# A change to a kernel

A Trainium2 kernel in Tile for eight cores. Each change is traced through the code before it is run; then its result is given, and at the end why.

## The inputs

From the reference program:

~~~python
kernel_name = 'mk_conv_attn_hybrid_d2_conv_nhwc768_r4_7e7bc7'
~~~

The reference program's inputs, by name, type and shape, before any split over the cores:

~~~text
x: bfloat16 [8, 32, 32, 192]
L0_conv_qkv_w: bfloat16 [192, 576]
L0_conv_qkv_b: bfloat16 [576]
L0_conv_proj_w: bfloat16 [192, 192]
L0_conv_proj_b: bfloat16 [192]
L0_conv_rel_pos_h: bfloat16 [63, 16]
L0_conv_rel_pos_w: bfloat16 [63, 16]
L1_attn_Wq: bfloat16 [192, 192]
L1_attn_bq: bfloat16 [192]
L1_attn_Wk: bfloat16 [192, 192]
L1_attn_bk: bfloat16 [192]
L1_attn_Wv: bfloat16 [192, 192]
L1_attn_bv: bfloat16 [192]
L1_ffn_W1: bfloat16 [16, 192, 192]
L1_ffn_b1: bfloat16 [16, 192]
L1_ffn_W2: bfloat16 [16, 192, 192]
L1_ffn_b2: bfloat16 [16, 192]
L1_ffn_Wg: bfloat16 [16, 192]
L1_ffn_bg: bfloat16 [16]
~~~

## The kernel

This version passes the check below. Parts that the changes do not touch are left out, as marked.

~~~python
import ml_dtypes
import numpy as np
from contextlib import ExitStack
import concourse.bass as bass
from concourse import mybir
from concourse.kernels.custom_comms.mesh import tile_mesh_allgather_device
BF = mybir.dt.bfloat16
F32 = mybir.dt.float32
U32 = mybir.dt.uint32
ACTF = mybir.ActivationFunctionType
OP = mybir.AluOpType
def input_shard_spec():
    return {"x": (("core_a", "core_b", "hbm"), None, None, None)}
def consts_np():
    c = {}
    c["ident"] = np.eye(128)
    oha = np.zeros((128, 8, 128))
    for kt in range(8):
        for q in range(128):
            m = (q % 4) * 4 + kt % 4
            for j in range(4):
                oha[32 * j + 16 + m, kt, q] = 1.0
# ... lines 23 to 52 left out
GROUP = [list(range(8))]
R_LO, R_HI = 1e-30, 1e25
def kernel(tc, ins, outs):
    nc = tc.nc
    V, S, G, T, SY = nc.vector, nc.scalar, nc.gpsimd, nc.tensor, nc.sync
# ... lines 58 to 60 left out
    with ExitStack() as es:
        cp = es.enter_context(tc.sbuf_pool(name="const", bufs=1))
        big = es.enter_context(tc.sbuf_pool(name="big", bufs=1))
        wk = es.enter_context(tc.sbuf_pool(name="work", bufs=2))
        pp = es.enter_context(tc.sbuf_pool(name="pp", bufs=8))
        up = es.enter_context(tc.psum_pool(name="up", bufs=1))
        mp = es.enter_context(tc.psum_pool(name="mp", bufs=2))
        dp = es.enter_context(tc.tile_pool(name="dp", bufs=1, space=bass.MemoryType.DRAM))
        def sb(name, shape, dt=BF, tag=None):
            return big.tile(shape, dt, name=name, tag=tag or name)
        ph = {"on": True, "n": 0}
        def mtile(shape, dt, name):
            ph["n"] += 1
            if ph["on"] and ph["n"] % 3 == 0:
                return scp.tile(shape, dt, tag="m3", name=name)
            return mp.tile(shape, dt, tag="m", name=name)
        def m32(name="m"):
            return mtile([128, 512], F32, name)
        def m16(name="mb"):
            return mtile([128, 1024], BF, name)
        ses = es.enter_context(ExitStack())
        scp = ses.enter_context(tc.psum_pool(name="scp", bufs=1))
        mses = es.enter_context(ExitStack())
        mses.enter_context(tc.manual_schedule(engines={mybir.EngineType.PE}))
        xsb = sb("xsb", [128, 8, 192])
        xv = x[0].rearrange("h w c -> (h w) c").rearrange("(p t) c -> p t c", p=128)
        def const(name, shape):
            arr = cnp[name].astype(ml_dtypes.bfloat16)
            d = nc.inline_tensor(arr, name="c_" + name)
            t = cp.tile(shape, BF, name="k_" + name)
            return d, t
# ... lines 92 to 112 left out
        gmA = cp.tile([128, 192], F32, name="gmA")
        gmB = cp.tile([64, 192], F32, name="gmB")
# ... lines 115 to 121 left out
        eps5 = cp.tile([128, 1], F32, name="eps5")
        V.memset(eps5[:], 1e-5)
        wtmp = cp.tile([128, 1], F32, name="wtmp")
        S.preload_act_table_set("natural_log_exp_and_others")
        S.activation(wtmp[:], eps5[:], ACTF.Exp)
        ZZ = sb("ZZ", [128, 12288], tag="Z")
        ZA = ZZ[:, 0:8192].rearrange("p (a b c d e) -> p a b c d e", a=8, b=4, c=2, d=4)
        ZB = ZZ[:, 8192:12288].rearrange("p (a b c) -> p a b c", a=32, b=4)
        V.memset(ZZ[:, 8192:12288].bitcast(U32), 0)
        V.memset(ZZ[:, 0:4096].bitcast(U32), 0)
        def pad_alloc(name):
            pa = sb(name + "pA", [128, 3, 4, 32])
            pb = sb(name + "pB", [65, 3, 4, 32])
            G.memset(pa[:].rearrange("p g j c -> p (g j c)").bitcast(U32), 0)
            G.memset(pb[:].rearrange("p g j c -> p (g j c)").bitcast(U32), 0)
            return pa, pb
        def pad_fill(p, a, b, off):
            G.tensor_copy(p[0][:, :, :, 0:16], a[:, off:off + 192].rearrange("p (g j c) -> p g j c", g=3, j=4))
            G.tensor_copy(p[1][:, :, :, 0:16], b[:, off:off + 192].rearrange("p (g j c) -> p g j c", g=3, j=4))
# ... lines 141 to 143 left out
        mhalf = cp.tile([128, 8], F32, name="mhalf")
# ... lines 145 to 152 left out
        KV = sb("KV", [128, 6144], tag="X1")
# ... lines 154 to 161 left out
        ones1 = cp.tile([1, 128], BF, name="ones1")
        G.memset(ones1[:], 1.0)
        px = scp.tile([128, 1024], F32, tag="sc3", name="px")
        xTA = px[:, 0:512].bitcast(BF)
        xTB = px[:, 512:1024].bitcast(BF)
        for tt in range(8):
            T.transpose(xTA[:, tt * 128:(tt + 1) * 128], xsb[:, tt, 0:128], ident[:])
        for tt in range(8):
            T.transpose(xTB[0:64, tt * 128:(tt + 1) * 128], xsb[:, tt, 128:192], ident[:])
        def fill_rel():
            zc = sb("zc", [128, 2048], tag="X2")
            mh = scp.tile([128, 1024], F32, tag="sc2", name="mh")
# ... lines 174 to 191 left out
        stA = wk.tile([128, 2, 6], F32, tag="gst", name="gstA")
        stB = wk.tile([128, 2, 6], F32, tag="gst", name="gstB")
        gs = wk.tile([128, 4], F32, tag="gs", name="gs")
        for h in range(2):
            V.bn_stats(stA[:, h, :], xTA[:, h * 512:h * 512 + 512])
        mvA = wk.tile([128, 2], F32, tag="gmv", name="mvA")
# ... lines 198 to 200 left out
        mvB = wk.tile([128, 2], F32, tag="gmv", name="mvB")
# ... lines 202 to 206 left out
        gps = up.tile([128, 512], F32, tag="u", name="gps")
        T.matmul(gps[:, 0:2], lhsT=gmA[:, 0:128], rhs=gs[:, 0:2], start=True, stop=False)
        T.matmul(gps[:, 0:2], lhsT=gmB[:, 0:128], rhs=gs[0:64, 2:4], start=False, stop=True)
        T.matmul(gps[0:64, 4:6], lhsT=gmA[:, 128:192], rhs=gs[:, 0:2], start=True, stop=False)
        T.matmul(gps[0:64, 4:6], lhsT=gmB[:, 128:192], rhs=gs[0:64, 2:4], start=False, stop=True)
        def norm_coef(n, ps, nm):
            g = wk.tile([128, 2], F32, tag="ngg", name="ngg" + nm)
            V.tensor_copy(g[0:n, :], ps)
            var = wk.tile([128, 1], F32, tag="ngv", name="ngv" + nm)
            V.scalar_tensor_tensor(var[0:n, :], g[0:n, 0:1], g[0:n, 0:1], g[0:n, 1:2], OP.mult, OP.subtract)
            lv = wk.tile([128, 1], F32, tag="ngl", name="ngl" + nm)
            S.activation(lv[0:n, :], var[0:n, :], ACTF.Ln, scale=-1.0, bias=eps5[0:n, :])
            rs = wk.tile([128, 1], F32, tag="ngr", name="ngr" + nm)
            S.activation(rs[0:n, :], lv[0:n, :], ACTF.Exp, scale=-0.5)
            nb = wk.tile([128, 1], F32, tag="ngb", name="ngb" + nm)
            V.scalar_tensor_tensor(nb[0:n, :], g[0:n, 0:1], -1.0, rs[0:n, :], OP.mult, OP.mult)
            return rs, nb
        wm = scp.tile([128, 1024], F32, tag="sc2", name="wm")
        def keep_warm(n, dst=None):
            d = wm if dst is None else dst
            for i in range(n):
                T.matmul(d[:, 0:512], lhsT=ident[:], rhs=w1A[:, 0:512], start=True, stop=True)
        keep_warm(12)
        rsA, nbA = norm_coef(128, gps[:, 0:2], "A")
        rsB, nbB = norm_coef(64, gps[0:64, 4:6], "B")
        for h in range(2):
            c = slice(h * 512, h * 512 + 512)
            V.tensor_scalar(xnA[:, c], xTA[:, c], rsA[:], nbA[:], OP.mult, OP.add)
            S.activation(xnB[0:64, c], xTB[0:64, c], ACTF.Identity, scale=rsB[0:64, :], bias=nbB[0:64, :])
        def q_alloc(nm):
            return [[[sb("%s%d%d%d" % (nm, v, a, b), [128, 3, 512], tag="Q%d%d" % (a, b + 2 * v)) for b in range(2)] for a in range(2)]
                    for v in range(2)]
        Qa = q_alloc("Qa")
        def proj_T(dst_ps, w, g, sA_, sB_, blk):
            c = slice(blk * 512, blk * 512 + 512)
            T.matmul(dst_ps, lhsT=w[0][:, g].rearrange("p j c -> p (j c)"), rhs=sA_[:, c], start=True, stop=False)
            T.matmul(dst_ps, lhsT=w[1][:, g].rearrange("p j c -> p (j c)"), rhs=sB_[:, c], start=False, stop=True)
        def k1(g, blk):
            c = slice(blk * 512, blk * 512 + 512)
            for v in range(2):
                ps = m32("k1ps")
                proj_T(ps[:], wk_[v], g, xnA, xnB, blk)
                V.tensor_tensor(Ka[v][:, g, c], ps[:], oh[v][:, c], OP.add)
        def q1_parts(g, blk, first=False):
            st = {}
            c = slice(blk * 512, blk * 512 + 512)
            ev = S.copy if first else V.tensor_copy
            def p0():
                ps = m32("q1ps")
                proj_T(ps[:], wq, g, xnA, xnB, blk)
                st["q"] = wk.tile([128, 512], BF, tag="qT", name="qT")
                ev(st["q"][:], ps[:])
            def pa(a):
                qT = st["q"]
                ra = m32("ra")
                for tl in range(4):
                    for cc in range(4):
                        lw = ZA[:, blk * 4 + tl, cc, a].rearrange("p j m -> p (j m)")
                        rq = qT[:, tl * 128:(tl + 1) * 128].rearrange("p (h c) -> p c h", c=4)[:, cc, :]
                        ro = ra[:, tl * 128:(tl + 1) * 128].rearrange("p (h c) -> p c h", c=4)[:, cc, :]
                        T.matmul(ro, lhsT=lw, rhs=rq, start=True, stop=True)
                if not first:
                    keep_warm(1, m32("kw"))
                for v in range(2):
                    V.scalar_tensor_tensor(Qa[v][a][blk][:, g, :], qT[:], 0.25, ra[:], OP.mult, OP.add)
                for v in range(2):
                    for j in (1 - v, 3 - v):
                        r = slice(32 * j, 32 * j + 32)
                        (V if first and a == 0 else G).tensor_copy(Qa[v][a][blk][r, g, :], st["w"][r, :])
            def pb():
                qT = st["q"]
                rb = m32("rb")
                for qh in range(32):
                    rq = qT[:].rearrange("p (t q) -> p t q", t=4)[:, :, 4 * qh:4 * qh + 4]
                    ro = rb[:].rearrange("p (t q) -> p t q", t=4)[:, :, 4 * qh:4 * qh + 4]
                    T.matmul(ro, lhsT=ZB[:, qh].rearrange("p j m -> p (j m)"), rhs=rq, start=True, stop=True)
                st["w"] = wk.tile([128, 512], BF, tag="RW", name="RW")
                ev(st["w"][:], rb[:])
            return [p0, pb, lambda: pa(0), lambda: pa(1)]
        def vproj(dst, sA_, sB_, wvA, wvB, t0):
            ps = m32("vps")
            for u in range(2):
                c = slice((t0 + u) * 128, (t0 + u) * 128 + 128)
                o = ps[:, u * 192:u * 192 + 192]
                T.matmul(o, lhsT=sA_[:, c], rhs=wvA, start=True, stop=False)
                T.matmul(o, lhsT=sB_[:, c], rhs=wvB, start=False, stop=True)
            V.tensor_copy(dst[:, t0:t0 + 2, :, 0:16], ps[:, 0:384].rearrange("p (t h c) -> p t h c", t=2, h=12))
        U_all = {}
        done = set()
        class Chain(list):
            rank = (0, 0)
        class Stream:
            def __init__(self):
                self.kind = {}
                self.cur = None
                self.pool = scp
                self.seq = [("sc2", 2, False), ("sc3", 2, True)]
                self.dense = False
                self.warm = (1, 1)
                self.hist = []
                self.ready = []
            def start(self, seq):
                self.flush()
                self.seq = seq
                self.warm = (2, 0)
            def bank(self, u):
                tag, w, _ = self.seq[0]
                if self.cur is None:
                    self.cur = self.pool.tile([128, w * 512], F32, tag=tag, name="sct")
                    self.pt = pp.tile([128, w * 512], BF, tag="P2", name="P")
                    self.units = []
                b = len(self.units)
                self.units.append((u, self.cur[:, b * 512:b * 512 + 512], self.pt[:, b * 512:b * 512 + 512]))
                if len(self.units) == w:
                    self.flush()
            def flush(self):
                if self.cur is None:
                    return
                w = len(self.units) * 512
                scores, scale, _ = self.kind[self.units[0][0][2]]
                if not self.seq[0][2]:
                    keep_warm(self.warm[1 if self.dense else 0], self.cur)
                scores(self.units)
                S.activation(self.pt[:, 0:w], self.cur[:, 0:w], ACTF.Exp, scale=scale)
                self.hist.append(self.units)
                self.cur = None
                end = self.seq[0][2]
                self.seq = self.seq[1:] + self.seq[:1]
                if end:
                    bgd.per += 1
                    bgd.run_urgent()
                    if bgd.two:
                        bgd.light(2)
                        self.emit_av(2)
                        bgd.dr += 1
                        self.dense = bgd.heavy(1 + bgd.dr % 2) > 0
                    else:
                        n = bgd.begin()
                        bgd.run(n // 2)
                        self.emit_av(2)
                        bgd.run(n - n // 2)
            def emit_av(self, keep):
                while len(self.hist) > keep:
                    self.ready += self.hist.pop(0)
                while len(self.ready) >= 4 or (keep == 0 and self.ready):
                    k = self.ready[0][0][2]
                    b = [u for u in self.ready[:4] if u[0][2] == k]
                    self.kind[k][2](b)
                    self.ready = self.ready[len(b):]
            def drain(self):
                self.flush()
                self.emit_av(0)
                bgd.run_urgent()
        class Background:
            def __init__(self):
                self.q = []
                self.credit = 0.0
                self.rate = 0.0
                self.urgent = []
                self.two = False
                self.per = 0
                self.at = {}
                self.L, self.D = [], []
                self.dr = 0
                self.tail = False
                self.alt = False
                self.cur = None
            def ready(self, g):
                k, lag = g
                if k == "slot":
                    return len(free) > lag
                return k in self.at and self.per >= self.at[k] + lag
            def light(self, limit):
                n = 0
                for ch in self.L:
                    if n >= limit:
                        break
                    while ch and isinstance(ch[0], tuple) and self.ready(ch[0]):
                        ch.pop(0)
                    if ch and not isinstance(ch[0], tuple):
                        ch.pop(0)()
                        n += 1
                self.L = [c for c in self.L if c]
            def heavy(self, limit):
                n = 0
                while n < limit:
                    if self.cur is None:
                        c = [ch for ch in self.D if self.ready(ch[0])]
                        if not c:
                            return n
                        self.cur = c[0]
                        self.D.remove(c[0])
                        self.cur.pop(0)
                    self.cur.pop(0)()
                    n += 1
                    if not self.cur:
                        self.cur = None
                return n
            def run_urgent(self):
                u, self.urgent = self.urgent, []
                for f in u:
                    f()
            def add(self, fns, n):
                self.q += list(fns)
                self.rate = len(self.q) / float(max(n, 1))
            def begin(self):
                if not self.q:
                    self.credit = 0.0
                    return 0
                self.credit = min(self.credit + self.rate, 8.0)
                n = min(int(self.credit), 3)
                self.credit -= n
                return n
            def run(self, n):
                while self.q and n > 0:
                    if isinstance(self.q[0], tuple):
                        if self.q[0] not in done:
                            return
                        self.q.pop(0)
                        continue
                    self.q.pop(0)()
                    n -= 1
            def flush(self):
                self.run_urgent()
                while self.q:
                    f = self.q.pop(0)
                    if not isinstance(f, tuple):
                        f()
        free = [("X1", 0), ("X1", 1), ("X2", 0), ("X2", 1)]
        bgd = Background()
        rcall = sb("rcall", [128, 192], F32)
        def norm_o(g, n, U, O, rc, key):
            nt = n // 128
            ub = wk.tile([128, 512], BF, tag="ub", name="ub")
            V.tensor_copy(ub[:, 0:n], U[:, 0:n])
            def rest():
                tp = m16("utp")
                for tl in range(nt):
                    T.transpose(tp[:, tl * 128:(tl + 1) * 128], ub[:, tl * 128:(tl + 1) * 128], ident[:])
                tv = tp[:, 0:n].rearrange("p (t j c) -> p t j c", t=nt, j=4)
                r4 = rc.rearrange("p (t j o) -> p t j o", t=nt, j=4)
                V.reciprocal(r4, tv[:, :, :, 16:17])
                V.tensor_tensor(O[:, 0:nt, g * 64:(g + 1) * 64].rearrange("p t (j c) -> p t j c", j=4),
                                tv[:, :, :, 0:16], r4.to_broadcast([128, nt, 4, 16]), OP.mult)
                done.add(key)
                bgd.at[key] = bgd.per
            bgd.urgent.append(rest)
        FIRST = [(0, 0), (0, 1), (0, 2), (1, 0)]
        def make_av(kind, Va, blocks, Os, rc0):
            U = {}
            st = {"k": 0}
            def av(units):
                for i in range(max(len(u[0][1]) for u in units)):
                    for (u, _, p) in units:
                        j, segs, _k = u
                        if i >= len(segs):
                            continue
                        blk, g, kt = segs[i]
                        off, n = blocks[blk]
                        key = (blk, g)
                        shared = kind == 2 and key in FIRST
                        if key not in U:
                            if kind == 2:
                                if "t" not in st:
                                    st["t"] = up.tile([128, 512], F32, tag="u", name="U2")
                                h = st["k"] % 4
                                st["k"] += 1
                                U[key] = [st["t"][:, h * 128:h * 128 + 128], 0]
                            else:
                                U[key] = [up.tile([128, 512], F32, tag="u", name="U"), 0]
                        ent = U[key]
                        T.matmul(ent[0][32 * j:32 * j + 32, 0:n], lhsT=Va[:, kt, 4 * g + j, :], rhs=p[:, i * n:(i + 1) * n],
                                 start=(kt == 0 and (not shared or key == FIRST[0])), stop=(kt == 7 and (not shared or key == FIRST[-1])))
                        ent[1] += 1
                        if ent[1] == 32 and (not shared or key == FIRST[-1]):
                            for k2 in (FIRST if shared else [key]):
                                b2, gg = k2
                                c = rc0 + (blocks[b2][0] // 128) * 12 + gg * 4 * (n // 128)
                                norm_o(gg, n, U[k2][0], Os[b2], rcall[:, c:c + 4 * (n // 128)], (kind, b2, gg))
                                del U[k2]
            return av
        t1 = sb("t1", [128, 8, 192], F32)
        def layernorm(t, tts, dst):
            n = len(tts)
            mv = wk.tile([128, 4, 2], F32, tag="lmv", name="lmv")
            for i, tt in enumerate(tts):
                st = wk.tile([128, 6], F32, tag="lst", name="lst")
                V.bn_stats(st[:], t[:, tt, :])
                V.bn_aggr(mv[:, i, :], st[:])
            ve = wk.tile([128, 4], F32, tag="lve", name="lve")
            V.tensor_scalar(ve[:, 0:n], mv[:, 0:n, 1], 1e-5, None, OP.add)
            rs = wk.tile([128, 4], F32, tag="lrs", name="lrs")
            G.tensor_tensor(rs[:, 0:n], ve[:, 0:n], mhalf[:, 0:n], OP.pow)
            nb = wk.tile([128, 4], F32, tag="lnb", name="lnb")
            V.scalar_tensor_tensor(nb[:, 0:n], mv[:, 0:n, 0], -1.0, rs[:, 0:n], OP.mult, OP.mult)
            for i, tt in enumerate(tts):
                V.tensor_scalar(dst(i), t[:, tt, :], rs[:, i:i + 1], nb[:, i:i + 1], OP.mult, OP.add)
        def to_T(src, dA, dB, co, nt):
            tp = m16("ttp")
            n = nt * 128
            for tl in range(nt):
                T.transpose(tp[:, tl * 128:(tl + 1) * 128], src(tl)[:, 0:128], ident[:])
            for tl in range(nt):
                T.transpose(tp[0:64, 512 + tl * 128:512 + (tl + 1) * 128], src(tl)[:, 128:192], ident[:])
            c = slice(co, co + n)
            V.tensor_copy(dA[:, c], tp[:, 0:n])
            V.tensor_copy(dB[0:64, c], tp[0:64, 512:512 + n])
        W = {}
        tn = {}
        def post1_parts(blk, O):
            st = {}
            off, n = blocks1[blk]
            nt = n // 128
            t0 = off // 128
            def proj(tp):
                ps = m32("pjp")
                for u in range(2):
                    tl = tp * 2 + u
                    c = slice(tl * 128, tl * 128 + 128)
                    o = ps[:, u * 192:u * 192 + 192]
                    T.matmul(o, lhsT=oTA[:, c], rhs=W["pw"][0][:], start=True, stop=False)
                    T.matmul(o, lhsT=oTB[:, c], rhs=W["pw"][1][:], start=False, stop=True)
                tt = t0 + tp * 2
                V.tensor_tensor(t1[:, tt:tt + 2, :].rearrange("p a b -> p (a b)"), ps[:, 0:384],
                                xsb[:, tt:tt + 2, :].rearrange("p a b -> p (a b)"), OP.add)
            def ln():
                st["tn"] = wk.tile([128, 4, 192], BF, tag="tn", name="tn")
                layernorm(t1, [t0 + i for i in range(nt)], lambda i: st["tn"][:, i, :])
            def fin():
                if blk == 0:
                    tn["A"] = sb("tnA", [128, 1024], tag="xnA")
                    tn["B"] = sb("tnB", [65, 1024], tag="xnB")
                    G.memset(tn["B"][64:65, :], 1.0)
                to_T(lambda tl: st["tn"][:, tl, :], tn["A"], tn["B"], off, nt)
            return ([lambda: to_T(lambda tl: O[:, tl, :], oTA, oTB, 0, nt), lambda: None] + [lambda tp=tp: proj(tp) for tp in range(nt // 2)]
                    + [ln, lambda: None, lambda: None, fin, lambda: None])
        Q2, K2 = {}, {}
        def qk2_parts(blk):
            off, n = blocks1[blk]
            half = off // 512
            def one(g, which):
                if half not in Q2:
                    Q2[half] = sb("Q2_%d" % half, [128, 3, 512], tag="Q0%d" % (half * 2))
                    K2[half] = sb("K2_%d" % half, [128, 3, 512], tag="Q1%d" % (half * 2))
                w, d = (W["k2"], K2) if which == "k" else (W["q2"], Q2)
                ps = m32("qk2")
                c = slice(off, off + n)
                T.matmul(ps[:, 0:n], lhsT=w[0][:, g].rearrange("p j c -> p (j c)"), rhs=tn["A"][:, c], start=True, stop=False)
                T.matmul(ps[:, 0:n], lhsT=w[1][:, g].rearrange("p j c -> p (j c)"), rhs=tn["B"][:, c], start=False, stop=True)
                V.tensor_copy(d[half][:, g, off % 512:off % 512 + n], ps[:, 0:n])
            r = []
            for g in range(3):
                r.append(lambda g=g: one(g, "k"))
                r.append(lambda g=g: one(g, "q"))
                if g == 0:
                    for tp in range(n // 256):
                        r.append(lambda tp=tp: vproj(Va2, tn["A"], tn["B"], W["v2"][0][:], W["v2"][1][:], off // 128 + tp * 2))
            return r
        blocks1 = {0: (0, 512), 1: (512, 256), 2: (768, 256)}
        def scores1(units):
            for i in range(max(len(u[0][1]) for u in units)):
                for (u, o, _) in units:
                    j, segs, _k = u
                    if i >= len(segs):
                        continue
                    blk, g, kt = segs[i]
                    off, n = blocks1[blk]
                    r = slice(64 * (j // 2), 64 * (j // 2) + 64)
                    T.matmul(o[:, i * n:(i + 1) * n], lhsT=Ka[j % 2][r, g, kt * 128:kt * 128 + 128],
                             rhs=Qa[j % 2][kt // 4][off // 512][r, g, off % 512:off % 512 + n], start=True, stop=True)
        O1 = {b: sb("O1_%d" % b, [128, n // 128, 192]) for b, (_, n) in blocks1.items()}
        sm = Stream()
        sm.kind[1] = (scores1, 1.0, make_av(1, Va1, blocks1, O1, 0))
        k1(0, 0)
        keep_warm(3)
# ... lines 582 to 584 left out
        def wload(name, wap, bap):
            a = sb(name + "A", [128, 192])
            b = sb(name + "B", [65, 192])
            SY.dma_start(out=a[:], in_=wap[0:128, :])
            SY.dma_start(out=b[0:64, :], in_=wap[128:192, :])
            SY.dma_start(out=b[64:65, :], in_=bap[:].unsqueeze(0))
            return a, b
        def load_w(n):
            if n[-1] == "1":
                ab = sb(n + "s", [128, 24, 192], tag="X2")
            else:
                ab = sb(n + "s", [128, 12288], tag="Z")[:, 0:4608].rearrange("p (a b) -> p a b", a=24)
            a, b = ab[:, 0:16, :], ab[:, 16:24, :]
            SY.dma_start(out=a, in_=ins[n][:, 0:128, :].rearrange("e h d -> h e d"))
            for hf in range(2):
                SY.dma_start(out=b[64 * hf:64 * hf + 64, :, :], in_=ins[n][8 * hf:8 * hf + 8, 128:192, :].rearrange("e h d -> h e d"))
            return a, b
        def loads2():
# ... lines 603 to 614 left out
            io_d = nc.inline_tensor(np.tile(np.arange(16, dtype=np.float32), (128, 1)), name="c_iota")
            W["iota"] = cp.tile([128, 16], F32, name="iota16")
# ... lines 617 to 622 left out
        xnd = [dp.tile([128, 1024], BF, name="xndA"), dp.tile([64, 1024], BF, name="xndB")]
# ... lines 624 to 628 left out
            def get():
                return W[key]
            def pA(i0):
                ps = m16("wtp")
                fa = get()[0].rearrange("p e d -> p (e d)")
                for u in range(4):
                    T.transpose(ps[:, u * 128:u * 128 + 128], fa[:, (i0 + u) * 128:(i0 + u + 1) * 128], ident[:])
                V.tensor_copy(dst[:, i0:i0 + 4, 0:128], ps[:, 0:512].rearrange("p (a b) -> p a b", a=4))
            def pB(i0):
                ps = m16("wtp")
                fb = get()[1].rearrange("p e d -> p (e d)")
                for u in range(4):
                    T.transpose(ps[:, u * 128:u * 128 + 128], fb[:, (i0 + u) * 128:(i0 + u + 1) * 128], ident[:])
                V.tensor_copy(dst[:].rearrange("p (hf i) c -> p i hf c", hf=2)[:, i0:i0 + 4, :, 128:192],
                              ps[:, 0:512].rearrange("p (i hf c) -> p i hf c", i=4, hf=2))
# ... lines 644 to 646 left out
        def wg_trans():
            ps = m16("wgp")
            T.transpose(ps[:, 0:16], W["wg"][:, 0:128], ident[0:16, 0:16])
            T.transpose(ps[:, 16:32], W["wg"][:, 64:192], ident[0:16, 0:16])
            V.tensor_copy(wgA[:], ps[:, 0:16])
            V.tensor_copy(wgB[:], ps[:, 16:32])
# ... lines 653 to 665 left out
        for blk in range(3):
# ... lines 667 to 670 left out
            for g in range(3):
                if blk == 0:
                    bgd.add(prep[(blk, g)], 7)
                for k0 in range(0, 8, m):
                    for j in (0, 2, 1, 3):
                        sm.bank((j, [(blk, g, kt) for kt in range(k0, k0 + m)], 1))
        blocks2 = {b: (128 * b, 128) for b in range(8)}
        def scores2(units):
            for i in range(max(len(u[0][1]) for u in units)):
                for (u, o, _) in units:
                    j, segs, _k = u
                    if i >= len(segs):
                        continue
                    blk, g, kt = segs[i]
                    off, n = blocks2[blk]
                    r = slice(32 * j, 32 * j + 32)
                    k4 = (kt % 4) * 128
                    T.matmul(o[:, i * n:(i + 1) * n], lhsT=K2[kt // 4][r, g, k4:k4 + 128],
                             rhs=Q2[off // 512][r, g, off % 512:off % 512 + n], start=True, stop=True)
        O2 = {b: sb("O2_%d" % b, [128, n // 128, 192]) for b, (_, n) in blocks2.items()}
        sm.kind[2] = (scores2, float(1.0 / np.sqrt(192.0)), make_av(2, Va2, blocks2, O2, 96))
        sm.flush()
        sm.flush()
        ses.close()
        ph["on"] = False
        ses = es.enter_context(ExitStack())
        scp = ses.enter_context(tc.psum_pool(name="scp2", bufs=1))
        sm.pool = scp
        moe_t = scp.tile([128, 512], F32, tag="moe", name="moe_t")
        sm.start([("sA", 2, False), ("sB", 2, True)])
        moe_ps = moe_t
        rh = sb("rh", [128, 16, 192], tag="KO")
# ... lines 703 to 711 left out
        def ffn(tt, last=False):
            st = {}
            def trans3(src):
                tp = m16("t3")
                for s, c0 in enumerate((0, 128, 64)):
                    T.transpose(tp[:, s * 128:(s + 1) * 128], src[:, c0:c0 + 128], ident[:])
                Sx = wk.tile([128, 3, 128], BF, tag="Sx", name="Sx", bufs=4)
                V.tensor_copy(Sx[:].rearrange("p a b -> p (a b)"), tp[:, 0:384])
                return Sx
# ... lines 721 to 728 left out
                def mul(r, s, par):
                    k = r.stop - r.start
                    V.tensor_tensor(mT[r, :, s, :], Sx[r, s, :].unsqueeze(1).to_broadcast([k, 8, 128]), Mv[r, :, par, :], OP.mult)
# ... lines 732 to 734 left out
                mul(slice(0, 128), 2, 1)
                st["mT"] = mT
                if tt in mout:
                    mout.remove(tt)
            def moe(k0, k1_, Wp, bs):
                mT = st["mT"]
                if k0 == 0:
                    st["ps"] = moe_ps
                    if bgd.tail:
                        bgd.alt = not bgd.alt
                        if bgd.alt:
                            st["ps"] = up.tile([128, 512], F32, tag="u", name="moe_u")
                o = st["ps"][:, 0:192]
                for k in range(k0, k1_):
                    T.matmul(o, lhsT=mT[:, k // 3, k % 3, :], rhs=Wp[:, k, :], start=(k == 0), stop=False)
                if k1_ == 24:
                    free.append(st["slot"])
                    T.matmul(o, lhsT=st["maskT"][:], rhs=bs[:], start=False, stop=True)
            def load_M():
                M = wk.tile([128, 16, 128], BF, tag="M", name="M", bufs=3)
                d = st["md"]
                ts = d.tensor if hasattr(d, "tensor") else d
                SY.dma_start(out=M[:], in_=bass.AP(ts, d.offset, [[0, 128], [128, 16], [1, 128]]))
                st["M"] = M
                mout.append(tt)
                assert len(mout) <= 3
            def a0d():
                V.tensor_tensor(t1[:, tt, :], t1[:, tt, :], O2[tt][:, 0, :], OP.add)
                tx = wk.tile([128, 256], BF, tag="tnx", name="tnx")
                layernorm(t1, [tt], lambda i: tx[:, 0:192])
                V.tensor_copy(tx[:, 192:256], tx[:, 0:64])
                st["tx"] = tx
            def a0p():
                st["S"] = trans3(st["tx"])
            def a1a():
                Sx = st["S"]
                lp = m32("lg")
                o = lp[:, 0:16]
                T.matmul(o, lhsT=Sx[:, 0, :], rhs=wgA[:], start=True, stop=False)
                T.matmul(o, lhsT=Sx[64:128, 2, :], rhs=wgB[64:128, :], start=False, stop=False)
                T.matmul(o, lhsT=ones1[:], rhs=W["bg"][:], start=False, stop=True)
                lg = wk.tile([128, 16], F32, tag="lgs", name="lgs")
                V.tensor_copy(lg[:], o)
                mk = wk.tile([128, 16], BF, tag="mk", name="mk")
                mx = wk.tile([128, 8], F32, tag="mx", name="mx")
                ix = wk.tile([128, 8], U32, tag="ix", name="ix")
                V.max_with_indices(mx[:], ix[:], lg[:])
                xf = wk.tile([128, 1], F32, tag="xf", name="xf")
                V.tensor_copy(xf[:], ix[:, 0:1])
                V.tensor_scalar(mk[:], W["iota"][:], xf[:], None, OP.is_equal)
                st["mk"] = mk
            def a1b():
                mtp = m16("mtp")
                T.transpose(mtp[0:16, 0:128], st["mk"][:], ident[:])
                maskT = wk.tile([16, 128], BF, tag="maskT%d" % tt, name="maskT", bufs=1)
                V.tensor_copy(maskT[:], mtp[0:16, 0:128])
                st["maskT"] = maskT
                if last:
                    M = wk.tile([128, 16, 128], BF, tag="M", name="M", bufs=3)
                    for h in range(2):
                        mb = scp.tile([128, 1024], F32, tag=("sA", "sB")[h], name="mb")
                        for e in range(8):
                            T.matmul(mb[:, e * 128:(e + 1) * 128], lhsT=W["sel"][:, h * 8 + e, :], rhs=maskT[:], start=True, stop=True)
                        S.copy(M[:, h * 8:h * 8 + 8, :].rearrange("p e t -> p (e t)"), mb[:])
                    st["M"] = M
                else:
                    d = dp.tile([16, 128], BF, tag="md%d" % tt, name="md%d" % tt)
                    SY.dma_start(out=d[:], in_=maskT[:])
                    st["md"] = d[:]
                    load_M()
            def m1(k0):
                moe(k0, k0 + 6, W1p, W["b1"])
                if k0 == 18:
                    bgd.at[("h", tt)] = bgd.per
                    if last or bgd.tail:
                        gdone.add(tt)
                        bgd.at[("g", tt)] = bgd.per
                        S.activation(hx[:, tt, 0:192], st["ps"][:, 0:192], ACTF.Gelu)
                        S.activation(hx[:, tt, 192:256], st["ps"][:, 0:64], ACTF.Gelu)
                        st["dup"] = True
                    else:
                        V.tensor_copy(hpre[:, tt, :], st["ps"][:, 0:192])
            def b0():
                if "dup" not in st:
                    (V if bgd.tail else G).tensor_copy(hx[:, tt, 192:256], hx[:, tt, 0:64])
                st["S"] = trans3(hx[:, tt, :])
            def dense(f):
                f.dense = True
                return f
            def m2(k0):
                moe(k0, k0 + 6, W2p, W["b2"])
                if k0 == 18:
                    bgd.at[("r", tt)] = bgd.per
                    V.tensor_tensor(res[:, tt, :], st["ps"][:, 0:192], t1[:, tt, :], OP.add)
            return {"a0d": a0d, "a0p": a0p, "a1a": a1a, "a1b": a1b, "ld": (load_M if not last else nop),
                    "x1": lambda: mask_mult("X1"), "m1": [dense(lambda k0=k0: m1(k0)) for k0 in (0, 6, 12, 18)],
                    "b0": b0, "x2": lambda: mask_mult("X2"), "m2": [dense(lambda k0=k0: m2(k0)) for k0 in (0, 6, 12, 18)]}
        def gelu(t0, t1_):
            S.activation(hx[:, t0:t1_, 0:192], hpre[:, t0:t1_, :], ACTF.Gelu)
        ov = out[:, :, :, :].rearrange("r h w c -> r (h w c)").rearrange("r (p f) -> p r f", p=128)
        def gather(t0, t1_):
            c = slice(t0 * 192, t1_ * 192)
            tile_mesh_allgather_device(tc, every[:, :, c], res[:, t0:t1_, :].rearrange("p t c -> p (t c)"), "R p f -> S p R f",
                                       replica_groups=GROUP)
            SY.dma_start(out=ov[:, :, c], in_=every[:, :, c])
        def merge(*ls):
            r = []
            n = max(len(l) for l in ls)
            for i in range(n):
                for l in ls:
                    if i < len(l):
                        r.append(l[i])
            return r
        def banks(segs):
            for k0 in range(0, len(segs), 4):
                for j in range(4):
                    sm.bank((j, segs[k0:k0 + 4], 2))
        def pairs(first, k0, k1_):
            return [(b, g, kt) for (b, g) in first for kt in range(k0, k1_)]
        F = {t: ffn(t, t == 7) for t in range(8)}
        def mark(f, key):
            def g():
                f()
                bgd.at[key] = bgd.per
            return g
        bgd.add([(1, 2, 2)] + post1_parts(2, O1[2]) + qk2_parts(2), 6)
        banks(pairs(FIRST[:2], 0, 4) + pairs(FIRST[:2], 4, 6))
        banks(pairs(FIRST[2:], 0, 4) + pairs(FIRST[2:], 4, 6))
        bgd.flush()
        bgd.two = True
        sm.warm = (2, 1)
        keep_warm(8, m32("kw"))
        for k in ("go", ("h", -1), ("h", -2), ("r", -1), ("r", -2)):
            bgd.at[k] = bgd.per
        bgd.L.append([wg_trans])
        bgd.D.append([("go", 0)] + wt1)
        bgd.D.append([("go", 0)] + wt2)
        def gelus(c, n):
            for t in range(c, c + n):
                if t in gdone:
                    return
            gelu(c, c + n)
            if not bgd.tail:
                keep_warm(10, m32("kw"))
            for t in range(c, c + n):
                gdone.add(t)
                bgd.at[("g", t)] = bgd.per
        def chain_a(t):
            f = F[t]
            return [((2, t, 2), 0), mark(f["a0d"], ("a0", t)), (("a0", t), 2 if t < 7 else 1), f["a0p"], f["a1a"], mark(f["a1b"], ("m", t)),
                    (("m", t), 3 if t < 7 else 1), ("slot", 0), mark(f["x1"], ("x1", t))]
        def chain_c(t):
            f = F[t]
            return [(("h", t), 0), f["ld"], (("g", t), 2 if t < 4 else 1), f["b0"], ("slot", 0), mark(f["x2"], ("x2", t))]
        def chain_d(t):
            f = F[t]
            d = Chain([(("x1", t), 2)] + f["m1"]), Chain([(("x2", t), 2)] + f["m2"])
            d[0].rank, d[1].rank = (0, t), (1, t)
            return d
        banks(pairs(FIRST, 6, 8))
        for b in range(1, 8):
            t = b - 1
            bgd.L = [chain_a(t)] + bgd.L
            if t in (1, 3):
                bgd.L.append([(("h", t), 1), lambda t=t: gelus(t - 1, 2)])
            bgd.L.append(chain_c(t))
            d1, d2 = chain_d(t)
            bgd.D.append(d1)
            bgd.D.append(d2)
            for g in range(1 if b == 1 else 0, 3):
                banks(pairs([(b, g)], 0, 8))
        sm.drain()
        def flag_sum():
            V.tensor_reduce(bsum[:], badall[:].rearrange("p r f -> p (r f)"), mybir.AxisListType.X, OP.add)
            V.tensor_copy(bsumb[:], bsum[:])
            ps = m32("fl")
            T.matmul(ps[0:1, 0:1], lhsT=bsumb[:], rhs=onesc[:], start=True, stop=True)
            V.tensor_copy(flag[:], ps[0:1, 0:1])
        bgd.tail = True
        F[7]["a0d"]()
        bgd.at[("a0", 7)] = bgd.per
        ok = wk.tile([128, 192], F32, tag="ok", name="ok", bufs=1)
        gsum = wk.tile([128, 1], F32, tag="gsum", name="gsum", bufs=1)
        bad = wk.tile([128, 16], BF, tag="bad", name="bad", bufs=1)
        V.tensor_scalar(ok[:], rcall[:], R_LO, None, OP.is_gt)
        V.scalar_tensor_tensor(ok[:], rcall[:], R_HI, ok[:], OP.is_lt, OP.mult, accum_out=gsum[:])
        V.tensor_scalar(bad[:], gsum[:].to_broadcast([128, 16]), 192.0, None, OP.not_equal)
        badall = wk.tile([128, 8, 16], BF, tag="badall", name="badall", bufs=1)
        tile_mesh_allgather_device(tc, badall[:], bad[:], "R p f -> S p R f", replica_groups=GROUP)
        bsum = wk.tile([128, 1], F32, tag="bsum", name="bsum", bufs=1)
        bsumb = wk.tile([128, 1], BF, tag="bsumb", name="bsumb", bufs=1)
        flag = wk.tile([1, 1], mybir.dt.int32, tag="flag", name="flag", bufs=1)
        onesc = cp.tile([128, 1], BF, name="onesc")
        V.memset(onesc[:], 1.0)
        bgd.L = [chain_a(7)[2:]] + bgd.L
        for t in range(4, 7):
            bgd.L.append([(("h", t), 0), lambda t=t: gelus(t, 1)])
        bgd.L.append(chain_c(7)[2:])
        d1, d2 = chain_d(7)
        bgd.D = sorted(bgd.D + [d1, d2], key=lambda c: c.rank)
        gs_ = [(0, 4), (4, 6)]
        n = 0
        while bgd.L or bgd.D or bgd.cur:
            bgd.per += 1
            n += 1
            assert n < 200
            bgd.light(3)
            bgd.heavy(2 if ("m", 7) in bgd.at and ("x1", 7) not in bgd.at else 1)
            if gs_ and all(("r", t) in bgd.at for t in range(*gs_[0])):
                gather(*gs_.pop(0))
        for g in gs_:
            gather(*g)
        flag_sum()
        gather(6, 8)
        ses.close()
        mses.close()
        fr = nc.values_load(flag[0:1, 0:1])
        with tc.If(fr > 0), ExitStack() as fes:
            scp = fes.enter_context(tc.psum_pool(name="scp3", bufs=1))
            xnA = sb("xnA3", [128, 1024], tag="xnA")
            xnB = sb("xnB3", [65, 1024], tag="xnB")
            G.memset(xnB[64:65, :], 1.0)
            SY.dma_start(out=xnA[:], in_=xnd[0][:])
            SY.dma_start(out=xnB[0:64, :], in_=xnd[1][:])
            eab = sb("eab3", [63, 2048], tag="hx")
            ea, eb = eab[:, 0:1024], eab[:, 1024:2048]
            SY.dma_start(out=ea, in_=e_d["ea"][:])
            SY.dma_start(out=eb, in_=e_d["eb"][:])
            ZZ = sb("ZZ3", [128, 12288], tag="Z")
            ZA = ZZ[:, 0:8192].rearrange("p (a b c d e) -> p a b c d e", a=8, b=4, c=2, d=4)
            ZB = ZZ[:, 8192:12288].rearrange("p (a b c) -> p a b c", a=32, b=4)
            V.memset(ZZ[:].bitcast(U32), 0)
            KV = sb("KV3", [128, 6144], tag="X1")
            Va1 = KV[:, 0:3072].rearrange("p (a b c) -> p a b c", a=8, b=12)
            Ka = [KV[:, 3072:6144].rearrange("p (a b) -> p a b", a=3), sb("KO3", [128, 3, 1024], tag="KO")[:]]
            G.memset(Va1, 1.0)
            Qa = q_alloc("Qb")
            fill_rel()
            for g in range(3):
                for blk in range(2):
                    k1(g, blk)
                    for f in q1_parts(g, blk, True):
                        f()
            for t0 in (0, 2, 4, 6):
                vproj(Va1, xnA, xnB, wvA, wvB, t0)
            def exact(head, tt, score, scale, Va, dst):
                ps = scp.tile([128, 1024], F32, tag="sc2", name="xs")
                for a in range(2):
                    score(ps[:, a * 512:a * 512 + 512], head // 4, slice(32 * (head % 4), 32 * (head % 4) + 32), tt, a)
                mx = wk.tile([128, 1], F32, tag="xmx", name="xmx")
                V.tensor_reduce(mx[:], ps[:], mybir.AxisListType.X, OP.max)
                nm = wk.tile([128, 1], F32, tag="xnm", name="xnm")
                V.tensor_scalar(nm[:], mx[:], -scale, None, OP.mult)
                P = pp.tile([128, 1024], BF, tag="P2", name="xP")
                S.activation(P[:], ps[:], ACTF.Exp, scale=scale, bias=nm[:])
                tp = m16("xtp")
                for kt in range(8):
                    T.transpose(tp[:, kt * 128:kt * 128 + 128], P[:, kt * 128:kt * 128 + 128], ident[:])
                PT = pp.tile([128, 1024], BF, tag="P2", name="xPT")
                V.tensor_copy(PT[:], tp[:])
                o = up.tile([128, 512], F32, tag="u", name="xo")
                for kt in range(8):
                    T.matmul(o[:, 0:32], lhsT=PT[:, kt * 128:kt * 128 + 128], rhs=Va[:, kt, head, :], start=(kt == 0), stop=(kt == 7))
                rc = wk.tile([128, 1], F32, tag="xrc", name="xrc")
                V.reciprocal(rc[:], o[:, 16:17])
                V.tensor_scalar(dst, o[:, 0:16], rc[:], None, OP.mult)
            def xs1(o, g, r, tt, a):
                c = (tt % 4) * 128
                j = r.start // 32
                rr = slice(64 * (j // 2), 64 * (j // 2) + 64)
                T.matmul(o, lhsT=Qa[j % 2][a][tt // 4][rr, g, c:c + 128], rhs=Ka[j % 2][rr, g, a * 512:a * 512 + 512], start=True, stop=True)
            def xs2(o, g, r, tt, a):
                c = (tt % 4) * 128
                T.matmul(o, lhsT=Q2[tt // 4][r, g, c:c + 128], rhs=K2[a][r, g, :], start=True, stop=True)
# ... lines 1009 to 1020 left out
            moe_ps = scp.tile([128, 512], F32, tag="moe", name="moe3")
# ... lines 1022 to 1040 left out
~~~

## The check

Each version is built for the chip and then run in the instruction-level simulator with its race detector on. The run must end, and the outputs must be finite and agree with the reference within bounds. A version can fail by a data race, a semaphore race, a deadlock, NaN or inf, wrong values, a read of memory that it has not written, or a refusal by the build. The simulator fills memory that was never written with NaN and refuses most reads of bytes that still belong to an earlier tile. Tile gives a tile its slot at its first write; tiles of one tag take their slots in the order in which the code first writes them, while other ready work may be reordered; a deadlock over slots is found when the kernel is built.

## Change 1, to the kernel above

~~~diff
--- before.py
+++ after.py
@@ -334,17 +334,16 @@
                 self.seq = self.seq[1:] + self.seq[:1]
                 if end:
                     bgd.per += 1
-                    bgd.run_urgent()
+                    u, bgd.urgent = bgd.urgent, []
+                    self.emit_av(2)
+                    for f in u:
+                        f()
                     if bgd.two:
                         bgd.light(2)
-                        self.emit_av(2)
                         bgd.dr += 1
                         self.dense = bgd.heavy(1 + bgd.dr % 2) > 0
                     else:
-                        n = bgd.begin()
-                        bgd.run(n // 2)
-                        self.emit_av(2)
-                        bgd.run(n - n // 2)
+                        bgd.run(bgd.begin())
             def emit_av(self, keep):
                 while len(self.hist) > keep:
                     self.ready += self.hist.pop(0)
@@ -437,7 +436,7 @@
         rcall = sb("rcall", [128, 192], F32)
         def norm_o(g, n, U, O, rc, key):
             nt = n // 128
-            ub = wk.tile([128, 512], BF, tag="ub", name="ub")
+            ub = wk.tile([128, 512], BF, tag="ub", name="ub", bufs=6)
             V.tensor_copy(ub[:, 0:n], U[:, 0:n])
             def rest():
                 tp = m16("utp")
@@ -862,7 +861,7 @@
         banks(pairs(FIRST[2:], 0, 4) + pairs(FIRST[2:], 4, 6))
         bgd.flush()
         bgd.two = True
-        sm.warm = (2, 1)
+        sm.warm = (2, 0)
         keep_warm(8, m32("kw"))
         for k in ("go", ("h", -1), ("h", -2), ("r", -1), ("r", -2)):
             bgd.at[k] = bgd.per
~~~

### Trace

1. The diff in order.
 - Hunk 1, `Stream.flush`: the pending list is taken into `u`, `emit_av(2)` runs, then the old `rest` closures run. In the two-phase branch `light` and `heavy` follow. In the other branch `bgd.run(n // 2)`, `emit_av(2)`, `bgd.run(n - n // 2)` becomes one `bgd.run(bgd.begin())`. It touches TensorE order, PSUM tags `u` and `m`, and the `ub` tiles.
 - Hunk 2: `ub` ([128, 512] BF, tag `ub`) goes from the pool's `bufs=2` to 6.
 - Hunk 3: `sm.warm` changes from `(2, 1)` to `(2, 0)`, so there are fewer filler matmuls into `self.cur`.

2. Are closures lost or run twice? `u, bgd.urgent = bgd.urgent, []` swaps in a fresh list before `emit_av(2)`. A `norm_o` called inside appends to the fresh list, and those closures run one period later, as before. `drain` still ends with `bgd.run_urgent()`, and `bgd.flush` begins with it. Every `rest` therefore runs once.

3. Do gates open at another time? `rest` does `done.add(key)` and `bgd.at[key] = bgd.per`. It still runs after `bgd.per += 1` and before `light` or `run`, so a gate such as `((2, t, 2), 0)` opens in the same period. The sequence of `mtile` calls (utp, then background work) is also unchanged, because `av` calls no `mtile`. `ph["n"] % 3` hence picks the same pool for each tile.

4. TensorE is under `manual_schedule`, so its order is the code order. Can the new order close a slot cycle through `ub`?
 - Kind 1, block 0: a key has 8 kt x 4 j = 32 segments. With one 512-wide segment per bank and four banks per period it lasts 8 periods. One `ub` arises when it finishes, and its transpose comes after the next period's `av`. That `av` opens the next `U` in the single `u` slot, which needs only `V.tensor_copy(ub[:, 0:n], U[:, 0:n])`. That copy takes a free `ub` slot.
 - Kind 2, `FIRST`: four keys end together, so `norm_o` is called four times in one `emit_av`. Their transposes now come after the next period's `av`. That `av` starts key (1, 1) with h = 4 % 4 = 0, over `st["t"][:, 0:128]`, and needs the first copy out of that bank. Four copies fit six slots without any transpose having run.
 - Afterwards a key has 8 segments in two chunks of four, times 4 j = 8 banks = 2 periods. So (1, 1) finishes after the period in which the four old closures have run, and outstanding copies fall to at most one. Even if a fifth were made before those closures, five is below six.
 - At the end, `emit_av(0)` in `drain` handles the remaining flushes of the last key, with at most one copy pending.
 No copy waits on a transpose that lies behind the matmul waiting for it, so six slots close the cycle that two slots would have opened.

5. Does accumulation in the `U2` bank suffer? `start=(kt == 0 and (not shared or key == FIRST[0]))` is unchanged, and `av` calls keep their order among themselves. The Trainium skill's PSUM page says a `first_mm` matmul clears the bits, not the data, over the bank and the quadrants written. A `start` for (1, 1) falls after all of `FIRST` has finished, so no open sum loses its bits. The `ub` copies of the other slices read data that stays. VectorE reads against TensorE writes in that bank are on one tile, whose same-bank accesses Tile serializes.

6. Does `av` now read `Va2` before its writer in code order? Previously `n // 2` background items preceded it within the period; now none do. Scores keep their place relative to the background, and `av` comes after its own scores.
 - kt 4 and 5: the first bank of that group holds `(0,0,4),(0,0,5),(0,1,4),(0,1,5)`. Its scores need `K2[1]` for g = 1. In `qk2_parts(1)` the `vproj` items follow g = 0 and precede `one(1, "k")`, so `Va2` tiles 4 and 5 are written earlier still.
 - kt 0 to 3: these come from `qk2_parts(0)`, which stands before block 1's parts in the same queue.
 - kt 6 and 7: `bgd.flush()` precedes `banks(pairs(FIRST, 6, 8))`.
 `Va2` is closed.

7. The same question for `Va1`. Period 0 leaves `hist` with two entries and emits nothing. Period 1 has four, pops two, and emits kt 0. A middle period p emits kt p-1. Background items traced before kt 0's `av` are now those of period 0 only, where formerly half of period 1's were included. Where the `vproj(Va1, ...)` items sit is in left-out lines (582 to 584, 653 to 665), so this cannot be decided here. Two whole flushes of lag, and the loss of at most two items, leave it a possible exposure to stale `Va1` values and not a shown fault.

8. Aliased tags: does any tile get a new owner before a moved read? `av` moves earlier in code, so its reads of `P` and `Va1` precede reuse of tags `P2` and `X1` by more than before. `rest` reads `ub`, which has its own tag, and writes `O1` or `O2` before `light` or `run` can call `a0d` or `to_T`. `ses.close()` concerns `scp` only; pending `P` lies in SBUF, and later `utp` tiles come from `mp`, since `ph["on"] = False`.

9. Warm-up of zero: `keep_warm(0, self.cur)` issues nothing. The first write of `self.cur` is then a score matmul with `start=True`. Two banks of four segments x 128 columns cover all 1024 columns that `ACTF.Exp` reads, so nothing unwritten is read. The filler results were overwritten anyway.

10. Space: `ub` grows by 4 x 1024 B = 4 KiB per partition. The total cannot be formed, as several allocations are left out. A per-tile `bufs` on `wk` already appears for `Sx` with 4. Operands and engines are unchanged.

11. Weighing: nothing printed leads to a fault. The riskiest new access is TensorE opening the next `U` before the pending transposes. It is closed by `bufs=6` on `ub` against at most five outstanding copies. What remains is the unseen position of the `Va1` projections and the unseen SBUF total. The forecast is that the version passes.

Verdict before the run: it passes the check (chance of passing: 77 in 100).

### Result

The version passed the check.

## Why change 1 passed

A near version deadlocked:

~~~text
concourse.bass_interp.DeadlockException: Deadlock detected!
Tile ub_2593 (needed by I-2594, InstTensorCopy from kernel.py::440) is waiting for a slot of tag 'ub' (without tag= or offset=, a tile's tag is its name) of pool 'work' (bufs=2); all of that tag's slots are held by ub_2589, ub_2591.
If the tiles on a line above must be live at the same time, raise bufs= for their tag or give some of them another tag.
Core 0, ins I-2596, InstTensorCopy from kernel.py::440 deadlocked waiting for instruction I-2594, InstTensorCopy from kernel.py::440 to start in instruction I-2596
[cut]
~~~

From that version to this one:

~~~diff
--- before.py
+++ after.py
@@ -437,5 +437,5 @@
         def norm_o(g, n, U, O, rc, key):
             nt = n // 128
-            ub = wk.tile([128, 512], BF, tag="ub", name="ub")
+            ub = wk.tile([128, 512], BF, tag="ub", name="ub", bufs=6)
             V.tensor_copy(ub[:, 0:n], U[:, 0:n])
             def rest():
~~~

The change puts `self.emit_av(2)` ahead of the old `rest` closures, so the next period's AV matmuls precede the transposes that release `ub`. TensorE keeps that order through `manual_schedule(engines={mybir.EngineType.PE})`.

The tightest place is the end of `FIRST`. Four keys finish in one `emit_av`, and `norm_o` makes four `ub` tiles and four VectorE copies out of the one bank `U2`. The next AV key, (1, 1), takes h = 4 % 4 = 0 in that bank.

The near version had the pool's `bufs=2` for that tag. Its message has ub_2593 waiting while ub_2589 and ub_2591 hold all slots, and I-2596 behind I-2594: third and fourth copies stuck, consistent with these four calls. The message as printed names no TensorE instruction. By the code the (1, 1) matmuls wait for all four copies, because Tile serializes two engines on one bank within a tensor, and the first two transposes lie behind those matmuls.

With `bufs=6` all four copies get slots at once. Key (1, 1) collects 16 of its 32 matmuls per period, so it adds no copy before those closures run. Four is the most outstanding there. The deciding rule, a tile waiting for a slot of its tag, comes from the message.

On a chip. No chip run of this version is shown, and a pass in the simulator leaves that open.

The trace in hindsight. Step 4 decided it: four `norm_o` calls in one `emit_av` against six slots.

Step 4 falls short where (1, 1) "needs the first copy out of that bank": the same-bank serialization that step 5 names also holds it for the other three. With the first copy alone, two slots would not have closed this cycle. Step 6's "`n // 2` background items" holds only while `bgd.two` is false; in the two-phase branch up to two `light` items preceded `av`. Step 7's "the loss of at most two items" is a loose bound, and the tight one is one: `begin` returns at most 3, and 3 // 2 = 1. Step 11's "at most five outstanding copies" is loose too: it is four at the `FIRST` burst.

Step 7 rested on the unseen `vproj(Va1, ...)` placement and step 10 on an unseen total. The pass settles both for the build and simulator.

To carry over. When transposes that release a tag's slots move behind later matmuls on a manually ordered TensorE, count the largest burst of tiles made before those transposes, and count every copy out of the shared PSUM bank that the matmuls must wait for.
